# A change to a kernel

A Trainium2 kernel in raw Bass. Each change is traced through the code before it is run; then its result is given, and at the end why.

## The inputs

From the reference program:

~~~python
kernel_name = 'mk_decoder_postln_d1_seqx_r8_faa8b7'
~~~

The reference program's inputs, by name, type and shape:

~~~text
x: float32 [8, 256, 128]
ctx_1024: float32 [8, 256, 128]
L0_attn_ln_w: float32 [128]
L0_attn_ln_b: float32 [128]
L0_attn_W_in: float32 [128, 580]
L0_attn_dt_bias: float32 [4]
L0_attn_A_log: float32 [4]
L0_attn_D: float32 [4]
L0_attn_rms_w: float32 [256]
L0_attn_W_out: float32 [256, 128]
L0_xattn_Wq: float32 [128, 128]
L0_xattn_bq: float32 [128]
L0_xattn_Wk: float32 [128, 128]
L0_xattn_bk: float32 [128]
L0_xattn_Wv: float32 [128, 128]
L0_xattn_bv: float32 [128]
L0_xattn_Wo: float32 [128, 128]
L0_xattn_bo: float32 [128]
L0_ffn_gate_kernel: float32 [128, 8]
L0_ffn_w0: float32 [8, 128, 512]
L0_ffn_w1: float32 [8, 128, 512]
L0_ffn_wo: float32 [8, 512, 128]
~~~

## The kernel

This version passes the check below. Parts that the changes do not touch are left out, as marked.

~~~python
from contextlib import ExitStack
import itertools
import numpy as np
import concourse.bass as bass
from concourse import mybir
F32 = mybir.dt.float32
F32R = mybir.dt.float32r
I32 = mybir.dt.int32
U32 = mybir.dt.uint32
BF16 = mybir.dt.bfloat16
ACT = mybir.ActivationFunctionType
ALU = mybir.AluOpType
AX_X = mybir.AxisListType.X
P = 128
B = 8
S = 256
D = 128
NT = B * S // P
TPS = S // P
DI = 256
NS = 32
NH = 4
# ... lines 23 to 26 left out
AH = 16
HD = D // AH
# ... lines 29 to 33 left out
NPAIR = PAIRS_B * B
LEAD = 13
NE = 8
FF = 512
FC = FF // P
BANK = 512
TOPK = 2
T = B * S
SLOT_TILES = TOPK * T // P + NE - 1
LT = T // P
PAIRS = T * TOPK
FULL_BATCHES = (5, 7)
FULL_TILES = [-(-(b * S * TOPK - NE * (P - 1)) // P) for b in FULL_BATCHES]
LAST_PART = len(FULL_BATCHES)
PART_BATCHES = (*FULL_BATCHES, B)
TILE_GROUPS = [slice(t, u) for t, u in zip([0, *FULL_TILES], [*FULL_TILES, SLOT_TILES])]
ROW, ROW_CODE, ROW_WEIGHT = D + 2, D, D + 1
EXPERT_ROWS = T + P
SLOT_ROWS = P + NE * EXPERT_ROWS
W_HEAD, W_REST = 0, 2 * FF
UP_ALL = 4 * FF // FF
W_RING = NT * D // FF
PIECES = 2 * NE
XG, AHEAD = 8, 4
XT, TURNED_AHEAD, DOWN_LAG, HS = 3, 2, 3, 3
SCALE = 1.0 / float(np.sqrt(np.float32(HD)))
LEADS_IN = 33
FIRST_TILES, FIRST_PACE, PACE = 7, 3, 4
GROUP = 4
TURNED_SUMS = 2
END_TILES, END_BY_ACT = (0, 2, 6, 10, 14, 16), 12
END_LAST = len(END_TILES) - 2
# ... lines 66 to 72 stand in the diff
UNREAD_IN_MIX = {1: S, 4: S, 5: P, 8: 3 * P, 9: S, 13: 3 * P, 16: 3 * P, 17: 3 * P, 21: S, 24: 3 * P}
COLUMN_HALVES = (slice(0, P // 2), slice(P // 2, P))
def columns(*widths):
    ends = list(itertools.accumulate(widths))
    return [slice(e - w, e) for e, w in zip(ends, widths)], ends[-1]
(IDENT, W_IN, LN_W, LN_B, DT_BIAS), N_FIRST = columns(P, DIN, 1, 1, NH)
(W_K, W_V, B_Q, B_K, B_V), N_KV = columns(D, D, 1, 1, D)
(ROPE_CS, W_O_MIX, A_LOG), N_MIX = columns(2 * TPS * 2 * ROPE, 2 * D, NH)
(CAUSAL, BELOW, ABOVE, EXPERT_OFFSET, W_Q, W_O, B_O, D_SKIP, RMS_W, GATE, MASK, CODES, SPARE, IOTA, ROW_BASE, FULL_BASE), N_REST = columns(
    P, P, P, 1, D, D, D, NH, 2, NE, NE, B * TOPK * TPS, SLOT_TILES, SLOT_TILES, 1, 1)
Y_RING = 6
class Queue:
    def __init__(self, engine):
        self.engine, self.reached = engine, {}
    def wait_ge(self, sem, value):
        if self.reached.get(id(sem), 0) < value:
            self.engine.wait_ge(sem, value)
            self.reached[id(sem)] = value
class Own:
    def __init__(self, queue, sem):
        self.queue, self.sem, self.n = queue, sem, 0
    def step(self, instruction):
        instruction.then_inc(self.sem, 1)
        self.n += 1
    def settle(self):
        self.queue.wait_ge(self.sem, self.n)
class Bank:
    def __init__(self, queue):
        self.queue, self.sem, self.value = queue, None, 0
    def freed_at(self, sem, value):
# ... lines 103 to 106 left out
def tile_step(t):
    return FIRST_PACE * min(t, FIRST_TILES) + PACE * max(t - FIRST_TILES, 0) - LEADS_IN
def mixer_step(n):
    for stage, lag in LAGS:
        for b in range(B):
# ... lines 112 to 119 left out
def after_attention(n):
    for (stage, lag), sooner in zip(AFTER, SOONER):
        for b in range(B):
# ... lines 123 to 142 left out
SOON_FROM = B - 2
CHOSEN_BY_POOL = 3
COUNTED = PAIRS_B * FULL_BATCHES[0] + 1 + 15
END_HALVES = {
    0: (("silu_table",), ("weigh", NPAIR // 2 - 1, 0), ("split_x2", B - 2)),
    1: (("weigh", NPAIR // 2 - 1, 1), ("evacuate", B - 1, 1)),
    2: (("rank_chosen", B - 3), ("place_chosen", B - 3)),
    4: (("gate_top", B - 2), ("choose", B - 2)),
    5: (("divide", B - 1, 0),),
    6: (("divide", B - 1, 1),),
    7: (("rank_chosen", B - 2), ("place_chosen", B - 2)),
    9: (("turn_heads", B - 1),),
    10: (("count_tiles", 1),),
    11: (("out_project", B - 1),),
    12: (("rank_tiles", 1),),
    13: (("x2_norm", B - 1),),
    14: (("place_tiles", 1),),
    15: (("split_x2", B - 1),),
    17: (("gate_top", B - 1), ("choose", B - 1)),
    19: (("rank_chosen", B - 1), ("place_chosen", B - 1)),
# ... lines 163 to 188 left out
def expert_halves():
    for i in range(SLOT_TILES + DOWN_LAG):
        first, second = [], []
# ... lines 192 to 195 left out
        if i == SLOT_TILES:
            second.append(("turn_hidden", i - 1))
        if i >= DOWN_LAG:
            second.append(("down", i - DOWN_LAG))
        if i + TURNED_AHEAD < SLOT_TILES:
            second.append(("turn_x2", i + TURNED_AHEAD))
        if 1 <= i < SLOT_TILES:
            second.append(("turn_hidden", i - 1))
        yield first
        yield second
# ... lines 206 to 216 left out
def middle_order():
    piece = whole_pieces = 0
    for n in range(FIRST_STEP, NPAIR):
        quad, odd = divmod(n, 2)
        exps = n if 0 <= n < NPAIR else None
        maxima = n + LEAD if 0 <= n + LEAD < NPAIR else None
        if exps is not None or maxima is not None:
            yield "scores", exps, maxima
        if exps is not None:
            yield "exps", exps
        if maxima is not None:
            yield "maxima", maxima
        for stage, lag in (("split_maxima", SPLIT_LAG), ("maxima_out", ROWS_LAG)):
            b, late = divmod(n + LEAD + 1 - lag, PAIRS_B)
            if not late and 1 <= b <= B:
                yield stage, b - 1
        yield from (stage for stage in after_attention(n) if stage[0] in READY)
        weighed = quad - 1
        if 0 <= weighed < NPAIR // 2:
            yield "weigh", weighed, odd
            if odd and weighed % GR == GR // 2 - 1:
                yield "evacuate", weighed // GR, 0
        yield from (stage for stage in after_attention(n) if stage[0] not in READY)
        yield from mixer_step(n)
        b, second = divmod(n - KEYS_FROM, 2)
        if 0 <= b < B:
            yield ("keys_values" if second else "turn_context"), b
        if n == LAST_MIXER + 4:
            for i in range(W_RING):
                yield "load_weights", i
        elif n >= LAST_MIXER + 6 and piece + whole_pieces < PIECES + NE:
            if (n - LAST_MIXER) % 3 == 2:
                yield "load_down", whole_pieces
                whole_pieces += 1
            else:
                yield "split_weights", piece
                if W_RING <= piece + 2 < PIECES:
# ... lines 254 to 260 stand in the diff
        elif n % PAIRS_B == GR - 1:
            yield "unread_step", n
        if n in UNREAD_IN_MIX:
            yield "unread_in_mix", UNREAD_IN_MIX[n]
    for h, half_tile in enumerate(expert_halves()):
        yield from END_HALVES.get(h, ())
        if 0 <= h - CLEAR_FROM < NE:
            yield "clear_rows", h - CLEAR_FROM
        yield from half_tile
HALF_SET, ZO_SET, E_SET, ZEROS_SET, VALS_ONES, ROUTE_CONSTS, W_OUT_SET = 1, 3, 4, 5, 6, 10, 12
ONE_SET, SP_IN, DT_READY, A_READY, AV_ZERO = 1, 2, 3, 4, 5
SP_EXP, SP_LN, NEG_A_EXP, CS_SET, DEC_SET = 1, 2, 3, 4, 7
SUMS_MM, CS_T = 1, 2
USED, SELECTED, ADDRESSED = 6, 7, 8
RANKED, ADDRESSES = 5, 6
SIGNALS = (
    "consts_g steps_pe steps_v steps_a own_v "
    "var own_g rstd xn xn_t hT proj_mm proj dts rot ctx_t cT kv_mm key_hi key_lo split_hi split_lo valsb "
    "bc_t bcT score_mm score diff fall xdt skip xdec decay mat state_mm state off_mm "
    "y_mm y_sum y_gated sq yT_t yT rms_in rms out_mm r1 ln1_var ln1_in ln1 x1 x1_t x1T "
    "q_mm max_mm nmax nm_split nm_t nm_out exp_mm probs av_mm av_lo av_hi heads_t o_norm o_t oT wo_mm "
    "r2 ln2_var ln2_in ln2 x2 x2_t x2T rows_x2 gate_mm logit ge topped chosen rank_mm counted w_hi w_lo "
    "xg_t xT_hi xT_lo up_mm sil hid turn_mm hsT down_mm y_add "
    "end_var end_in end_scaled end_ln out_act out_dve"
).split()
ARRIVALS = (
    "rows0 rows1 rows2 rows3 ctx_g0 ctx_g1 w_first w_kv w_rest init_dram cs_out cs0 cs1 cs2 cs3 kw0 kw1 kr0 kr1 kr2 kr3 qw0 qw1 "
    "qr0 qr1 qr2 qr3 mr0 mr1 mr2 mr3 e0 e1 e2 e3 w_down slots0 slots1 g0 g1 g2 g3 g4 g5 g6 g7 "
    "y_out0 y_out1 y_out2 y_out3 y_out4 y_out5 out_done"
).split()
def build(nc, A, out):
    ctx = ExitStack()
    with ctx:
        def sb(name, shape, dt=F32):
            return ctx.enter_context(nc.sbuf_tensor(name, shape, dt))
        psum = ctx.enter_context(nc.psum_tensor("banks", [P, 8, BANK], F32))
        def bank(n, k=1):
            return psum[:, n, :] if k == 1 else psum[:, n:n + k, :].rearrange("p k n -> p (k n)")
        s = {name: ctx.enter_context(nc.semaphore(f"s_{name}")) for name in SIGNALS}
        a = {name: ctx.enter_context(nc.semaphore(f"a_{name}")) for name in ARRIVALS}
        TE, V, C, G = nc.tensor, nc.vector, nc.scalar, nc.gpsimd
        EXPS, MAXIMA, AV, MISC, Y_SUMS, MIX = bank(0, 2), bank(2, 2), bank(4), bank(5), bank(6), bank(7)
        first, kv, rest = sb("first", [P, N_FIRST]), sb("kv", [P, N_KV]), sb("rest", [P, N_REST])
        ident, w_in, dt_bias = first[:, IDENT], first[:, W_IN], first[:, DT_BIAS]
        wk, wv, bv = kv[:, W_K], kv[:, W_V], kv[:, B_V]
        causal, after, before = rest[:, CAUSAL], rest[:, BELOW], rest[:, ABOVE]
# ... lines 307 to 309 left out
        ctx_in = sb("ctx_in", [P, NT, D])
# ... lines 311 to 320 left out
        vals = sb("vals", [P, NT, AH, HD + 1])
        cT = sb("cT", [P, 2, S])
        x1 = sb("x1", [P, NT, D])
        avT = sb("avT", [P, 2 * BANK])
# ... lines 325 to 400 left out
        q_dram = nc.dram_tensor("q_dram", [B, P, NP, S], F32, kind="Internal").ap()
        k_dram = nc.dram_tensor("k_dram", [B, P, NP, S], F32, kind="Internal").ap()
        y_dram = nc.dram_tensor("y_dram", [PAIRS + Y_RING * P, D], F32, kind="Internal").ap()
        slots_dram = nc.dram_tensor("slots_dram", [SLOT_ROWS, ROW], F32, kind="Internal").ap()
        cs_dram = nc.dram_tensor("cs_dram", [NT * NH, P], F32, kind="Internal").ap()
        zo = avT[:, 0:2 * S].rearrange("p (i q) -> p i q", i=2)
        xn = x1
        bc = proj[:, :, 2 * DI:DZ].rearrange("p t (m n) -> p m t n", m=2)
        dts_flat = dts[:, :, :].rearrange("p t h -> p (t h)")
        work = ctx_in[:, :, :].rearrange("p t d -> p (t d)")
        early = probs_all[:, :, :, :, :].rearrange("p n j k q -> p (n j k q)")
        decays = [flat[:, 0:3 * NH * P].rearrange("p (r h l) -> p r h l", r=3, h=NH) for flat in (early, work)]
        split_k = early[:, 3 * NH * P:3 * NH * P + 4 * S].bitcast(F32R).rearrange("p (n i q) -> p n i q", n=2, i=2)
        yT = w_in[:, 0:TPS * 2 * P].rearrange("p (k c l) -> p k c l", k=TPS, c=2)
        x2T = cT[:, 1, :]
        x2 = x_in
        oT = r2_oT[:, S:2 * S]
        r2 = r2_oT[:, 0:S].rearrange("p (k d) -> p k d", k=TPS)
        w_raw = work.rearrange("p (r n) -> p r n", n=FF)
        y_slot = x1[:, 0:Y_RING, :]
        to_slots = x1[:, Y_RING, 0:SLOT_TILES]
        flat_q = scores_in[:, :, :, :].rearrange("p n r s -> p (n r s)")
        xg_end, xT_end = XG * ROW, XG * ROW + 2 * XT * D
        xg = flat_q[:, 0:xg_end].bitcast(F32).rearrange("p (n d) -> p n d", n=XG)
        xT = flat_q[:, xg_end:xT_end].rearrange("p (n i c) -> p n i c", n=XT, i=2)
        sil = work[:, 0:2 * FF].rearrange("p (n c) -> p n c", n=2)
        hid = work[:, 2 * FF:4 * FF].rearrange("p (n c) -> p n c", n=2)
        all_up = w_split[:, :, :].rearrange("p e n -> p (e n)")
        all_down = w_down[:, :, :].rearrange("p e n -> p (e n)")
        y_back = [x1[:, :, :],
                  vals[:, :, :, :].rearrange("p t h d -> p (t h d)")[:, 0:NT * D].rearrange("p (t d) -> p t d", d=D)]
        def probs(n):
# ... lines 433 to 438 stand in the diff
            return ap.rearrange("b (t p) d -> p (b t) d", p=P)
        def y_rows(k):
            return y_dram[Y_RING * P + k * T:Y_RING * P + (k + 1) * T].rearrange("(p t) d -> p t d", t=NT)
        def end_groups():
            for g in range(END_LAST + 1):
                yield g, slice(END_TILES[g], END_TILES[g + 1])
        W_FIRST, W_KV, W_REST_N = 16, 16, 16 * 2
        INIT = 16 * 3
        MAX_ROWS = 16
        def sums_turned(t):
            return (AV, MISC)[t]
        def second_slot(n):
            return n - LEAD > LAST_MIXER and (n - LEAD - LAST_MIXER) % 2 == 1
        def maxima_of(n):
            return bank(6, 2) if second_slot(n) else MAXIMA
        def up_bank(i, j):
            return bank(2 * ((i + 1) % 2) + j)
        def hidden_bank(i):
            return bank(4) if i < TURNED_ALONE else bank(4 + i % 2)
        def tile_sums(part):
            sums = bank(2) if part == 0 else MISC
            at = sums[0:1, P:P + 2 * P].rearrange("p (i c) -> p i c", i=2)[:, :, 0:len(range(SLOT_TILES)[TILE_GROUPS[part]])]
            return sums[:, 0:1], at
        def tile_counts(part):
            if part:
                return count[:, :], used_s[:, :]
            return bank(2)[:, 2 * NE:3 * NE], bank(2)[:, NE:NE + 1]
        def tile_ready(i):
            return 3 * sum(i >= n for n in FULL_TILES) + ADDRESSED
        def shared(i):
            y, turned = bank(6 + i % 2)[:, 0:D], bank(6 + i % 2)[:, D:2 * D]
# ... lines 470 to 475 left out
        def sync_program():
# ... lines 477 to 484 left out
            load_tiles(ctx_in, "ctx_1024", 0, 8, a["ctx_g0"])
            load_tiles(ctx_in, "ctx_1024", 8, 8, a["ctx_g1"])
            SY.dma_start(rest[:, :], A["rest"]).then_inc(a["w_rest"], 16)
            q.wait_ge(s["consts_g"], ZO_SET)
            for i, dram in enumerate((q_dram, k_dram)):
                SY.dma_start(dram.rearrange("b p c q -> p c b q")[:, 3],
                             zo[:, i, :].unsqueeze(1).to_broadcast([P, B, S])).then_inc(a["init_dram"], 16)
            q.wait_ge(s["consts_g"], ZEROS_SET)
            SY.dma_start(slots_dram[0:P, :], zeros[:, :]).then_inc(a["init_dram"], 16)
            def keys_values(b):
                slot = b % 2
                head, rest = (split_k[:, slot, i, :].bitcast(F32) for i in range(2))
                q.wait_ge(s["key_hi"], b + 1)
                SY.dma_start(k_dram[b, :, 0:3:2, :], head.unsqueeze(1).to_broadcast([P, 2, S])).then_inc(a[f"kw{slot}"], 16)
                q.wait_ge(s["key_lo"], b + 1)
                SY.dma_start(k_dram[b, :, 1, :], rest).then_inc(a[f"kw{slot}"], 16)
            def query(b):
                slot = b % 2
                head, rest = (split_qk[:, slot, i, :].bitcast(F32) for i in range(2))
                q.wait_ge(s["split_hi"], b + 1)
                q.wait_ge(s["split_lo"], b + 1)
                SY.dma_start(q_dram[b, :, 0:2, :], head.unsqueeze(1).to_broadcast([P, 2, S])).then_inc(a[f"qw{slot}"], 16)
                SY.dma_start(q_dram[b, :, 2, :], rest).then_inc(a[f"qw{slot}"], 16)
# ... lines 508 to 552 left out
            def mixer_left():
                q.wait_ge(s["x1"], NT)
                q.wait_ge(s["q_mm"], B)
                q.wait_ge(a["qw0"], 32 * B // 2)
                q.wait_ge(a["qw1"], 32 * B // 2)
# ... lines 558 to 570 left out
            for order in (front_order, middle_order):
                for stage, *at in order():
                    if stage in stages:
                        stages[stage](*at)
            all_scattered(q)
            for g, tt in end_groups():
                SY.dma_start(y_back[0][:, tt, :], y_rows(0)[:, tt, :]).then_inc(end_rows(g), 16)
            for g, tt in end_groups():
                q.wait_ge(s["out_act"], min(tt.stop, END_BY_ACT))
                q.wait_ge(s["out_dve"], tt.stop - END_BY_ACT)
                SY.dma_start(tiles(out)[:, tt, :], x2[:, tt, :]).then_inc(a["out_done"], 16)
            q.wait_ge(a["out_done"], 16 * (END_LAST + 1))
        def tensor_program():
            q = Queue(nc.tensor)
            misc, mix_bank = Bank(q), Bank(q)
            misc.freed_at(s["fall"], TURNED_SUMS)
            def turn_normed(t):
                slot = t % 2
                q.wait_ge(a["w_first"], W_FIRST)
                q.wait_ge(s["xn"], t + 1)
                q.wait_ge(s["hT"], t - 1)
                TE.transpose(bank(slot)[:, 0:P], xn[:, t, :], ident).then_inc(s["xn_t"], 1)
            def project(t):
                slot = t % 2
                pb = bank(2 + 2 * slot, 2)
                q.wait_ge(s["hT"], t + 1)
                q.wait_ge(s["proj"], t - 1)
                q.wait_ge(s["dts"], t - 1)
                TE.matmul(pb[:, 0:BANK], hT[:, slot, :], w_in[:, 0:BANK], start=True, stop=True)
                TE.matmul(pb[:, BANK:DIN], hT[:, slot, :], w_in[:, BANK:DIN], start=True, stop=True).then_inc(s["proj_mm"], 1)
# ... lines 601 to 618 stand in the diff
                q.wait_ge(s["rot"], GROUP // TPS * (g + 1))
                q.wait_ge(s["proj"], NT)
                q.wait_ge(s["dts"], NT)
                for i in range(2):
                    m = TE.transpose(bank(g)[:, i * P:(i + 1) * P],
                                     rot[:, i, GROUP * g:GROUP * (g + 1), :].rearrange("p t n -> p (t n)"), ident)
                m.then_inc(s["bc_t"], 1)
            def unread(k, n=S):
                q.wait_ge(s["proj"], NT)
                q.wait_ge(s["dts"], NT)
                for _ in range(k):
                    TE.matmul(bank(5)[:, 0:n], ident, w_in[:, 0:n], start=True, stop=True)
            def sums():
                q.wait_ge(s["steps_v"], A_READY)
                a_flat = a_raw[:, :, :].rearrange("p t h -> p (t h)")
                TE.matmul(bank(6)[0:NT * NH, 0:P], a_flat, causal, start=True, stop=True)
                TE.matmul(bank(7)[:, 0:NT * NH], after, a_flat, start=True, stop=True).then_inc(s["steps_pe"], 1)
                unread(1, P)
                q.wait_ge(s["steps_a"], CS_SET)
                TE.transpose(bank(6)[:, P:P + NT * NH], cs_rows[:, :], ident[0:NT * NH, 0:NT * NH]).then_inc(s["steps_pe"], 1)
                unread(1, P)
                q.wait_ge(s["steps_a"], CS_SET + 2)
                for t in range(TURNED_SUMS):
                    for h in range(NH):
                        m = TE.transpose(sums_turned(t)[:, h * P:(h + 1) * P], cs[:, t, h:h + 1].to_broadcast([P, P]), ident)
                    m.then_inc(s["steps_pe"], 1)
            def unread_step(n):
# ... lines 646 to 655 stand in the diff
                    TE.matmul(MIX[:, 0:S], ident, kv[:, 0:S], start=True, stop=True)
                    return
                if n > ALL_MAXIMA:
                    q.wait_ge(s["nmax"], NPAIR)
                    TE.matmul(MAXIMA[:, BANK:BANK + S], ident, kv[:, 0:S], start=True, stop=True)
                    return
                q.wait_ge(s["steps_v"], AV_ZERO)
                for _ in range(1 + (n > 4 and n % PAIRS_B < GR)):
                    TE.matmul(AV[:, S:2 * S], ident, kv[:, 0:S], start=True, stop=True)
            def unread_in_mix(width):
                mix_bank.wait()
                TE.matmul(MIX[:, 0:width], ident, kv[:, 0:width], start=True, stop=True)
            def score_tiles():
                q.wait_ge(s["bcT"], NT // GROUP)
                for t in range(NT):
                    at, g = in_group(t)
                    m = TE.matmul(bank(t % GROUP)[:, g * P:(g + 1) * P], bcT[at, g, 0, :], bcT[at, g, 1, :],
                                  start=True, stop=True, tile_position=(at.start, 0))
                m.then_inc(s["score_mm"], 1)
            def mix_matrix(t):
                b, k = divmod(t, TPS)
                if k == 0:
                    at, _ = in_group(t + 1)
                    q.wait_ge(s["steps_a"], DEC_SET)
                    q.wait_ge(s["xdec"], b + 1)
                    mix_bank.wait()
                    TE.matmul(MIX[at, 0:DI], rot[:, 0, t, :], xdec[:, b % 2].rearrange("p h c -> p (h c)"),
                              start=True, stop=True, tile_position=(0, at.start)).then_inc(s["state_mm"], 1)
                    mix_bank.freed_at(s["state"], b + 1)
            def mix(t):
# ... lines 686 to 701 left out
            def turn_mixed(b):
# ... lines 703 to 706 left out
                for k in range(TPS):
                    for c in range(2):
                        m = TE.transpose(MIX[:, (2 * k + c) * P:(2 * k + c + 1) * P], y[:, bb, k, c * P:(c + 1) * P], ident)
# ... lines 710 to 720 left out
            def turn_x1(b):
                q.wait_ge(s["x1"], TPS * b + 2)
                mix_bank.wait()
                for k in range(TPS):
                    m = TE.transpose(MIX[:, k * P:(k + 1) * P], x1[:, TPS * b + k, :], ident)
                m.then_inc(s["x1_t"], 1)
                mix_bank.freed_at(s["x1T"], b + 1)
            def query(b):
                mix_bank.wait()
                q.wait_ge(s["x1T"], b + 1)
                TE.matmul(MIX[:, S:2 * S], wq[:, :], x1T[:, :], start=True, stop=True).then_inc(s["q_mm"], 1)
                mix_bank.freed_at(s["split_lo"], b + 1)
            def maximum(n, k, i):
                b, pr = divmod(n, PAIRS_B)
                ring, (r, half) = b % RING, divmod(pr, 2)
                j = 2 * half + i
                rows_j = slice(32 * j, 32 * j + 32)
                return TE.matmul(maxima_of(n)[:, i * BANK + k * S:i * BANK + (k + 1) * S],
                                 queries[rows_j, ring, r, k * P:(k + 1) * P], keys[rows_j, ring, r, :],
                                 start=True, stop=True, tile_position=(32 * j, 0))
            def exponent(n, k, i):
                b, pr = divmod(n, PAIRS_B)
                ring, (r, half) = b % RING, divmod(pr, 2)
                j = 2 * half + i
                rows_j = slice(32 * j, 32 * j + 32)
                return TE.matmul(EXPS[:, i * BANK + k * S:i * BANK + (k + 1) * S],
                                 keys[rows_j, ring, r, k * P:(k + 1) * P], queries[rows_j, ring, r, :],
                                 start=True, stop=True, tile_position=(32 * j, 0))
            def scores(n, later):
                if later is not None:
# ... lines 751 to 756 stand in the diff
                        q.wait_ge(s["y_sum"], NT)
                        mix_bank.wait()
                    q.wait_ge(s["score"], GROUP)
                if n is not None:
                    b = n // PAIRS_B
                    q.wait_ge(a[f"mr{b % RING}"], MAX_ROWS * (b // RING + 1))
                    q.wait_ge(s["probs"], n)
                    q.wait_ge(s["valsb"], NT)
                    q.wait_ge(s["key_lo"], B)
                for k in range(TPS):
                    for i in range(2):
                        last = k == TPS - 1 and i == 1
                        if n is not None:
                            m = exponent(n, k, i)
                            if last:
                                m.then_inc(s["exp_mm"], 1)
                        if later is not None:
                            m = maximum(later, k, i)
                            if last:
                                m.then_inc(s["max_mm"], 1)
            def maxima_out(b):
                q.wait_ge(s["nm_split"], 2 * (b + 1))
                misc.wait()
                for k in range(TPS):
                    m = TE.transpose(MISC[0:2 * AH, k * P:(k + 1) * P],
                                     nm_parts[:, k].rearrange("p j i r -> p (j i r)").bitcast(F32), ident)
                m.then_inc(s["nm_t"], 1)
                misc.freed_at(s["nm_out"], b + 1)
            def weigh(quad, k):
# ... lines 786 to 791 left out
                for j in range(GJ):
                    m = TE.matmul(AV[32 * j:32 * j + HD + 1, r % 2 * S:(r % 2 + 1) * S],
                                  vals[:, TPS * b + k, GR * j + r, :], probs(2 * quad + j // 2)[:, j % 2, k, :],
# ... lines 795 to 797 left out
            def divide(b, half):
# ... lines 799 to 801 left out
                for g in range(4):
                    m = TE.transpose(MISC[:, g * P:(g + 1) * P], avT[:, g * S + half * P:g * S + (half + 1) * P], ident)
                m.then_inc(s["heads_t"], 1)
                misc.freed_at(s["o_norm"], TPS * b + half + 1)
            def turn_heads(b):
                q.wait_ge(s["o_norm"], TPS * b + 2)
                misc.wait()
                for k in range(TPS):
                    m = TE.transpose(MISC[:, k * P:(k + 1) * P], o_sb[:, k, :], ident)
# ... lines 811 to 822 left out
            def split_x2(b):
                misc.wait()
                if b < B - 2:
                    unread(2)
                q.wait_ge(s["x2"], TPS * b + 2)
                for k in range(TPS):
                    m = TE.transpose(MISC[:, k * P:(k + 1) * P], x2[:, TPS * b + k, :], ident)
# ... lines 830 to 871 left out
            def turn_x2(i):
# ... lines 873 to 876 left out
                TE.transpose(shared(i)[1], xg[:, i % XG, 0:D], ident).then_inc(s["xg_t"], 1)
# ... lines 878 to 895 left out
            def turn_hidden(i):
                slot = i % 2
                q.wait_ge(s["hid"], i + 1)
                q.wait_ge(s["av_lo"], B)
                q.wait_ge(s["av_hi"], B)
# ... lines 901 to 903 left out
                for c in range(FC):
                    m = TE.transpose(hidden_bank(i)[:, c * P:(c + 1) * P], hid[:, slot, c * P:(c + 1) * P], ident)
# ... lines 906 to 922 left out
                          turn_x1=turn_x1, query=query, scores=scores, maxima_out=maxima_out, weigh=weigh,
                          divide=divide, turn_heads=turn_heads, out_project=out_project, split_x2=split_x2,
                          gate_top=gate_top, rank_chosen=rank_chosen, rank_tiles=rank_tiles, place_tiles=place_tiles,
                          turn_x2=turn_x2, expert_of=expert_of, up=up, turn_hidden=turn_hidden, down=down)
            for stage, *at in middle_order():
                if stage in middle:
                    middle[stage](*at)
        def vector_program():
            q = Queue(nc.vector)
            own = Own(q, s["own_v"])
            def norm_inputs(g):
                tt = range(4 * g, 4 * g + 4)
                q.wait_ge(a[f"rows{g}"], 16)
                for t in tt:
                    own.step(V.bn_stats(stats[:, t, :], x_in[:, t, :]))
                own.settle()
                for t in tt:
                    V.bn_aggr(mv[:, t, :], stats[:, t, :]).then_inc(s["var"], 1)
                if g:
                    return
                q.wait_ge(s["rstd"], 1)
                for t in tt:
                    V.tensor_scalar(xn[:, t, :], x_in[:, t, :], mv[:, t, 0:1], rstd[:, t:t + 1],
                                    ALU.subtract, ALU.mult).then_inc(s["xn"], 1)
            def project(t):
                q.wait_ge(s["proj"], t + 1)
                q.wait_ge(a["w_first"], W_FIRST)
                pb = bank(2 + 2 * (t % 2), 2)
                V.tensor_tensor(dts[:, t, :], pb[:, DZ:DIN], dt_bias[:, :], ALU.add).then_inc(s["dts"], 1)
# ... lines 952 to 964 stand in the diff
                cos, sin = (rope_cs[:, i, :].rearrange("p (t m n) -> p m t n", t=TPS, m=2) for i in range(2))
                q.wait_ge(s["proj"], TPS * b + 2)
                q.wait_ge(a["w_rest"], W_REST_N)
                q.wait_ge(s["rot"], b)
                for e in range(2):
                    own.step(V.tensor_tensor(rsc[:, :, :, e::2], bc[:, :, tt, 1 - e:ROPE:2], sin[:, :, :, e::2], ALU.mult))
                own.step(V.tensor_tensor(rot[:, :, tt, 0:ROPE], bc[:, :, tt, 0:ROPE], cos, ALU.mult))
                own.step(V.tensor_copy(rot[:, :, tt, ROPE:NS], bc[:, :, tt, ROPE:NS]))
                own.settle()
                V.tensor_tensor(rot[:, :, tt, 0:ROPE], rot[:, :, tt, 0:ROPE], rsc[:, :, :, :], ALU.add).then_inc(s["rot"], 1)
            def softplus():
                q.wait_ge(s["dts"], NT)
                V.scalar_tensor_tensor(sp_d[:, :], dts_flat, -1.0, dts_flat, ALU.mult, ALU.min).then_inc(s["steps_v"], 1)
                q.wait_ge(s["steps_a"], SP_EXP)
                own.step(V.tensor_scalar(sp_d[:, :], sp_e[:, :], 1.0, -1.0, ALU.add, ALU.add))
                own.settle()
                own.step(V.tensor_single_scalar(sp_q[:, :], sp_d[:, :], 0.0, ALU.is_equal))
                own.settle()
                q.wait_ge(s["steps_a"], SP_LN)
                own.step(V.tensor_tensor(sp_l[:, :], sp_l[:, :], sp_q[:, :], ALU.add))
                own.step(V.tensor_tensor(sp_d[:, :], sp_d[:, :], sp_q[:, :], ALU.add))
                own.settle()
                own.step(V.reciprocal(sp_q[:, :], sp_d[:, :]))
                own.settle()
                own.step(V.tensor_tensor(sp_l[:, :], sp_l[:, :], sp_q[:, :], ALU.mult))
                own.settle()
                own.step(V.tensor_tensor(sp_l[:, :], sp_l[:, :], sp_e[:, :], ALU.mult))
                own.settle()
                V.scalar_tensor_tensor(dts_flat, dts_flat, 0.0, sp_l[:, :], ALU.max, ALU.add).then_inc(s["steps_v"], 1)
# ... lines 994 to 997 left out
            def score_tiles():
                q.wait_ge(s["score_mm"], 1)
                for j in range(GROUP):
                    V.tensor_tensor(scores[:, j::GROUP, :], bank(j).rearrange("p (g l) -> p g l", l=P),
# ... lines 1002 to 1050 left out
            def query(b):
                slot = b % 2
                q.wait_ge(s["split_hi"], b + 1)
                V.scalar_tensor_tensor(split_qk[:, slot, 1, :], MIX[:, S:2 * S], kv[:, B_Q],
                                       split_qk[:, slot, 0, :].bitcast(F32), ALU.add, ALU.subtract).then_inc(s["split_lo"], 1)
# ... lines 1056 to 1063 left out
            def evacuate(b, half):
                if half:
# ... lines 1066 to 1068 left out
                    V.tensor_copy(avT[:, BANK:], AV).then_inc(s["av_hi"], 1)
            def divide(b, half):
# ... lines 1071 to 1073 left out
                own.step(V.reciprocal(rec[:, :].rearrange("p (r j) -> p r j", r=GR), av[:, :, :, HD]))
                own.settle()
                q.wait_ge(s["o_t"], b)
                V.tensor_tensor(o_sb[:, half, :].rearrange("p (j r d) -> p r j d", r=GR, d=HD), av[:, :, :, 0:HD],
                                rec[:, :].rearrange("p (r j) -> p r j", r=GR).unsqueeze(3).to_broadcast([P, GR, GJ, HD]),
# ... lines 1079 to 1117 left out
            def rank_chosen(b):
                codes = rest[:, CODES].rearrange("p (b n) -> p b n", b=B)
# ... lines 1120 to 1178 left out
            def up(i):
                slot = i % 2
                q.wait_ge(s["sil"], i + 1)
                q.wait_ge(s["turn_mm"], i - 1)
                V.tensor_tensor(hid[:, slot, :], sil[:, slot, :], up_bank(i, 1), ALU.mult).then_inc(s["hid"], 1)
# ... lines 1184 to 1218 left out
                own.settle()
                for t in range(tt.start, tt.stop):
                    own.step(V.bn_aggr(mv[:, t, :], stats[:, t, :]))
                own.settle()
                V.tensor_scalar(rs_u[:, tt], mv[:, tt, 1], 1.0, 4 * 1e-5, ALU.mult, ALU.add).then_inc(s["end_var"], 1)
                if g < END_LAST:
                    V.tensor_scalar(end_mean[:, tt], mv[:, tt, 0], -1.0, None, ALU.mult).then_inc(s["end_in"], 1)
            for t in range(END_BY_ACT, NT):
                if t < END_TILES[END_LAST]:
                    q.wait_ge(s["end_scaled"], END_LAST)
                else:
                    q.wait_ge(s["end_ln"], END_LAST + 1)
                V.tensor_scalar(x2[:, t, :], x2[:, t, :], mv[:, t, 0:1], rstd[:, t:t + 1],
                                ALU.subtract, ALU.mult).then_inc(s["out_dve"], 1)
        def scalar_program():
            q = Queue(nc.scalar)
            C.dma_start(first[:, :], A["first"]).then_inc(a["w_first"], 16)
            C.dma_start(kv[:, :], A["kv"]).then_inc(a["w_kv"], 16)
            C.preload_act_table_set("silu_and_others")
            def turn_normed(t):
                slot = t % 2
                q.wait_ge(s["xn_t"], t + 1)
                q.wait_ge(a["w_first"], W_FIRST)
                q.wait_ge(s["proj_mm"], t - 1)
                C.activation(hT[:, slot, :], bank(slot)[:, 0:P], ACT.Identity,
                             bias=first[:, LN_B], scale=first[:, LN_W]).then_inc(s["hT"], 1)
            def project(t):
                q.wait_ge(s["proj_mm"], t + 1)
                C.activation(proj[:, t, :], bank(2 + 2 * (t % 2), 2)[:, 0:DZ], ACT.Silu).then_inc(s["proj"], 1)
# ... lines 1248 to 1260 stand in the diff
                q.wait_ge(s["steps_v"], ONE_SET)
                C.activation(sp_e[:, :], sp_d[:, :], ACT.Exp).then_inc(s["steps_a"], 1)
                q.wait_ge(s["steps_a"], SP_EXP)
                C.activation(sp_l[:, :], sp_e[:, :], ACT.Ln, bias=one[:, :]).then_inc(s["steps_a"], 1)
                q.wait_ge(a["w_rest"], W_REST_N)
                C.activation(neg_a[:, :], neg_a[:, :], ACT.Exp).then_inc(s["steps_a"], 1)
            def turn_bc(g):
                q.wait_ge(s["bc_t"], g + 1)
                C.activation(bcT[:, g].rearrange("p i l -> p (i l)"), bank(g)[:, 0:2 * P], ACT.Identity).then_inc(s["bcT"], 1)
            def sums():
                q.wait_ge(s["steps_pe"], SUMS_MM)
                C.activation(cs_rows[:, :], bank(6)[0:NT * NH, 0:P], ACT.Identity).then_inc(s["steps_a"], 1)
                C.activation(dec[:, :, :].rearrange("p t h -> p (t h)"), bank(7)[:, 0:NT * NH], ACT.Exp).then_inc(s["steps_a"], 1)
                q.wait_ge(s["steps_pe"], CS_T)
                turned = bank(6)[:, P:P + NT * NH]
                C.activation(cs[:, :, :].rearrange("p t h -> p (t h)"), turned, ACT.Identity).then_inc(s["steps_a"], 1)
                C.activation(ecs[:, :, :].rearrange("p t h -> p (t h)"), turned, ACT.Exp).then_inc(s["steps_a"], 1)
            def mix_exps(t):
                wide = cs_wide[:, t % 4].rearrange("p h l -> p (h l)")
                if t < TURNED_SUMS:
                    q.wait_ge(s["steps_pe"], CS_T + t + 1)
                    for h in range(NH):
                        fall = C.activation(cs_wide[:, t, h, :], sums_turned(t)[:, h * P:(h + 1) * P], ACT.Relu,
                                            scale=-1.0, bias=cs[:, t, h:h + 1])
                    fall.then_inc(s["fall"], 1)
                else:
                    q.wait_ge(s["diff"], t + 1 - TURNED_SUMS)
                    C.activation(wide, wide, ACT.Relu, scale=-1.0).then_inc(s["fall"], 1)
                q.wait_ge(s["fall"], t + 1)
                q.wait_ge(s["y_mm"], t - 2)
                if t >= EARLY_TILES:
                    q.wait_ge(s["ctx_t"], B)
                C.activation(decay_of(t).rearrange("p h l -> p (h l)"), wide,
                             ACT.Exp, scale=-1.0).then_inc(s["decay"], 1)
            def mix_matrix(t):
                b, k = divmod(t, TPS)
                if k == 0:
# ... lines 1298 to 1300 left out
                    C.activation(state[at, :], MIX[at, 0:DI], ACT.Identity).then_inc(s["state"], 1)
            def mix_square(t):
# ... lines 1303 to 1306 left out
                C.activation(ysq[:, :], y[:, b % 2, k, :], ACT.Square, accum_out=ss[:, b % 2, k:k + 1]).then_inc(s["sq"], 1)
            def turn_mixed(b):
                q.wait_ge(s["yT_t"], b + 1)
                q.wait_ge(s["out_mm"], b)
                C.activation(yT[:, :, :, :].rearrange("p k c l -> p (k c l)"), MIX, ACT.Identity).then_inc(s["yT"], 1)
            def turn_x1(b):
                q.wait_ge(s["x1_t"], b + 1)
                q.wait_ge(s["q_mm"], b)
                C.activation(x1T[:, :], MIX[:, 0:S], ACT.Identity).then_inc(s["x1T"], 1)
            def query(b):
                slot = b % 2
                q.wait_ge(s["q_mm"], b + 1)
                q.wait_ge(a[f"qw{slot}"], 32 * (b // 2))
                C.activation(split_qk[:, slot, 0, :], MIX[:, S:2 * S], ACT.Identity, bias=kv[:, B_Q]).then_inc(s["split_hi"], 1)
            def maxima_out(b):
# ... lines 1322 to 1324 left out
                C.activation(nm_rows[:, :], MISC[0:2 * AH, 0:S], ACT.Identity).then_inc(s["nm_out"], 1)
            def exps(n):
# ... lines 1327 to 1329 left out
                for r in range(2):
                    q.wait_ge(a[f"kw{r}"], 32 * B // 2)
                C.activation(probs(n).rearrange("p j k q -> p (j k q)"), EXPS, ACT.Exp,
                             scale=SCALE).then_inc(s["probs"], 1)
            def evacuate(b, half):
                if half == 0:
# ... lines 1336 to 1338 left out
                    C.activation(avT[:, 0:BANK], AV, ACT.Identity).then_inc(s["av_lo"], 1)
            def turn_heads(b):
                q.wait_ge(s["o_t"], b + 1)
                q.wait_ge(s["wo_mm"], b)
                C.activation(oT, MISC[:, 0:S], ACT.Identity).then_inc(s["oT"], 1)
            def split_x2(b):
                q.wait_ge(s["x2_t"], b + 1)
                q.wait_ge(s["gate_mm"], b)
                C.activation(x2T[:, :], MISC[:, 0:S], ACT.Identity).then_inc(s["x2T"], 1)
                q.wait_ge(s["x2"], TPS * (b + 1))
                q.wait_ge(a[f"slots{b % 2}"], 16 * TOPK * TPS * (b // 2))
                C.activation(rows[:, b % 2, :, :, 0:D], x2[:, TPS * b:TPS * b + TPS, :].unsqueeze(1).to_broadcast([P, TOPK, TPS, D]),
                             ACT.Identity).then_inc(s["rows_x2"], 1)
            def split_weights(n):
                e, i = divmod(n, 2)
                q.wait_ge(a[f"e{n % W_RING}"], 16 * (n // W_RING + 1))
                C.activation(w_split[:, e, W_HEAD + i * FF:W_HEAD + (i + 1) * FF], w_raw[:, n % W_RING, :],
                             ACT.Identity).then_inc(s["w_hi"], 1)
            def silu_table():
                C.preload_act_table_set("silu_and_others")
            def turn_x2(i):
                q.wait_ge(s["xg_t"], i + 1)
                q.wait_ge(s["up_mm"], i - XT + 1)
                C.activation(xT[:, i % XT, 0, :], shared(i)[1], ACT.Identity).then_inc(s["xT_hi"], 1)
            def up(i):
                slot = i % 2
                q.wait_ge(s["up_mm"], i + 1)
                q.wait_ge(s["hid"], i - 1)
                C.activation(sil[:, slot, :], up_bank(i, 0), ACT.Silu).then_inc(s["sil"], 1)
            def turn_hidden(i):
                slot = i % 2
                q.wait_ge(s["turn_mm"], i + 1)
                q.wait_ge(s["down_mm"], i - HS + 1)
                C.activation(hsT[:, i % HS, :], hidden_bank(i), ACT.Identity).then_inc(s["hsT"], 1)
# ... lines 1373 to 1384 left out
            for g, tt in end_groups():
                C.dma_start(y_back[1][:, tt, :], y_rows(1)[:, tt, :]).then_inc(end_rows(g), 16)
            for g, tt in end_groups():
# ... lines 1388 to 1390 left out
                for t in range(tt.start, min(tt.stop, END_BY_ACT)):
                    C.activation(x2[:, t, :], x2[:, t, :], ACT.Identity, scale=rstd[:, t:t + 1],
                                 bias=end_mean[:, t:t + 1]).then_inc(s["out_act"], 1)
        def pool_program():
# ... lines 1395 to 1499 left out
            G.memset(vals[:, :, :, HD:HD + 1], 1.0).then_inc(s["consts_g"], 1)
# ... lines 1501 to 1531 left out
def shape_constants():
# ... lines 1533 to 1535 left out
    row_of = T * (n // TPS) + TPS * np.arange(B)[:, None] + n % TPS
    slot = np.arange(SLOT_TILES)[None, :]
    same = np.ones((P, 1))
    tables = [(CAUSAL, i <= j), (BELOW, i > j), (ABOVE, i < j), (EXPERT_OFFSET, i // LT * FF), (ROW_BASE, P + i // LT * EXPERT_ROWS + P * (i % LT)),
              (FULL_BASE, 2 * P - 1 + i // LT * EXPERT_ROWS + P * (i % LT)),
              (MASK, i // LT == np.arange(NE)[None, :]),
              (CODES, Y_RING * P + NT * i + row_of.reshape(1, -1)), (SPARE, i + P * (slot % Y_RING)), (IOTA, same * slot)]
# ... lines 1543 to 1555 left out
def arrays_of(inputs):
# ... lines 1557 to 1561 left out
    arrays["kv"] = packed(N_KV, [(W_K, w["L0_xattn_Wk"].T), (W_V, w["L0_xattn_Wv"].T), (B_Q, w["L0_xattn_bq"][:, None]),
                                 (B_K, w["L0_xattn_bk"][:, None]), (B_V, w["L0_xattn_bv"])])
# ... lines 1564 to 1569 left out
def kernel(**inputs):
# ... lines 1571 to 1575 left out
    out = nc.dram_tensor("out", (B, S, D), F32, kind="ExternalOutput").ap()
# ... lines 1577 to 1579 left out
~~~

## The check

Each version is built for the chip and then run in the instruction-level simulator with its race detector on. The run must end, and the outputs must be finite and agree with the reference within bounds. A version can fail by a data race, a semaphore race, a deadlock, NaN or inf, wrong values, a read of memory that it has not written, or a refusal by the build. The simulator fills memory that was never written with NaN and refuses most reads of bytes that still belong to an earlier tile.

## Change 1, to the kernel above

~~~diff
--- before.py
+++ after.py
@@ -66,7 +66,8 @@
 LAGS = (('load_queries', 12), ('query', 11), ('turn_x1', 10), ('mix_norm', 9), ('mix_residual', 7), ('mix_project', 7), ('turn_mixed', 6))
 TILE_LAGS = (('mix_square', 5), ('mix', 3), ('mix_matrix', 0), ('mix_exps', -1), ('scale_inputs', -5), ('mask_decays', -3), ('load_sums', -10))
 ALL_MAXIMA = NPAIR - LEAD
-KEYS_FROM = -LEADS_IN
+KEYS_FROM = -LEADS_IN - 1
+KEYS_LAST = KEYS_FROM + 2 * B - 1
 EARLY_TILES = 7
 FIRST_STEP, UNREAD_FROM = -LEADS_IN - 10, -LEADS_IN
 SPLIT_LAG, ROWS_LAG = 0, 3
@@ -254,7 +255,7 @@
                     yield "load_weights", piece + 2
                 piece += 1
         yield from tiles_step(n)
-        if 0 <= b < B and second:
+        if KEYS_FROM <= n <= KEYS_LAST:
             pass
         elif UNREAD_FROM <= n < 4 and n != 2 or n >= ALL_MAXIMA - 1:
             yield "unread_step", n
@@ -433,6 +434,10 @@
             return probs_all[:, n % 4]
         def decay_of(t):
             return decays[t >= EARLY_TILES][:, t % 3]
+        def context_bank(b):
+            return bank(2 * (b % 2))
+        def key_bank(b):
+            return bank(2 * (b % 2) + 1)
         def in_group(t):
             return slice(32 * (t % GROUP), 32 * (t % GROUP) + NS), t // GROUP
         def tiles(ap):
@@ -601,18 +606,18 @@
             def turn_context(b):
                 q.wait_ge(a[f"ctx_g{b // 4}"], 16)
                 q.wait_ge(s["score"], GROUP)
-                q.wait_ge(s["valsb"], TPS * b)
-                for k in range(TPS):
-                    m = TE.transpose(bank(0)[:, k * P:(k + 1) * P], ctx_in[:, TPS * b + k, :], ident)
+                q.wait_ge(s["valsb"], TPS * (b - 1))
+                for k in range(TPS):
+                    m = TE.transpose(context_bank(b)[:, k * P:(k + 1) * P], ctx_in[:, TPS * b + k, :], ident)
                 m.then_inc(s["ctx_t"], 1)
             def keys_values(b):
                 slot = b % 2
                 q.wait_ge(s["cT"], b + 1)
                 q.wait_ge(a["w_kv"], W_KV)
-                q.wait_ge(s["key_lo"], b)
-                TE.matmul(bank(1)[:, 0:S], wk[:, :], cT[:, slot, :], start=True, stop=True).then_inc(s["kv_mm"], 1)
-                for k in range(TPS):
-                    m = TE.matmul(bank(0)[:, S + k * P:S + (k + 1) * P], cT[:, slot, k * P:(k + 1) * P], wv[:, :],
+                q.wait_ge(s["key_lo"], b - 1)
+                TE.matmul(key_bank(b)[:, 0:S], wk[:, :], cT[:, slot, :], start=True, stop=True).then_inc(s["kv_mm"], 1)
+                for k in range(TPS):
+                    m = TE.matmul(context_bank(b)[:, S + k * P:S + (k + 1) * P], cT[:, slot, k * P:(k + 1) * P], wv[:, :],
                                   start=True, stop=True)
                 m.then_inc(s["kv_mm"], 1)
             def turn_bc(g):
@@ -646,10 +651,9 @@
                 if n < 0:
                     q.wait_ge(s["score"], GROUP)
                     q.wait_ge(a["w_kv"], W_KV)
-                    if n >= -LEAD:
-                        q.wait_ge(s["valsb"], NT)
+                    q.wait_ge(s["valsb"], NT)
                     for _ in range(1 + (n >= -9)):
-                        TE.matmul((EXPS if n >= -LEAD else MAXIMA[:, BANK:])[:, 0:S], ident, kv[:, 0:S], start=True, stop=True)
+                        TE.matmul(EXPS[:, 0:S], ident, kv[:, 0:S], start=True, stop=True)
                     return
                 if n in (ALL_MAXIMA - 1, ALL_MAXIMA):
                     q.wait_ge(s["nmax"], NPAIR - 1)
@@ -751,6 +755,8 @@
                     b = later // PAIRS_B
                     q.wait_ge(a[f"qr{b % RING}"], 64 * (b // RING + 1))
                     q.wait_ge(a[f"kr{b % RING}"], 64 * (b // RING + 1))
+                    q.wait_ge(s["valsb"], NT)
+                    q.wait_ge(s["key_lo"], B)
                     slots = 2 if later - LEAD > LAST_MIXER else 1
                     q.wait_ge(s["nmax"], later - slots + 1)
                     if second_slot(later):
@@ -952,13 +958,13 @@
             def keys_values(b):
                 slot = b % 2
                 q.wait_ge(s["key_hi"], b + 1)
-                V.scalar_tensor_tensor(split_k[:, slot, 1, :], bank(1)[:, 0:S], kv[:, B_K],
+                V.scalar_tensor_tensor(split_k[:, slot, 1, :], key_bank(b)[:, 0:S], kv[:, B_K],
                                        split_k[:, slot, 0, :].bitcast(F32), ALU.add, ALU.subtract).then_inc(s["key_lo"], 1)
                 q.wait_ge(s["kv_mm"], 2 * b + 2)
                 q.wait_ge(s["consts_g"], VALS_ONES)
                 for k in range(TPS):
                     V.tensor_tensor(
-                        vals[:, TPS * b + k, :, 0:HD], bank(0)[:, S + k * P:S + (k + 1) * P].rearrange("p (h d) -> p h d", d=HD),
+                        vals[:, TPS * b + k, :, 0:HD], context_bank(b)[:, S + k * P:S + (k + 1) * P].rearrange("p (h d) -> p h d", d=HD),
                         bv[:, :].rearrange("p (h d) -> p h d", d=HD), ALU.add).then_inc(s["valsb"], 1)
             def rotate(b):
                 tt = slice(TPS * b, TPS * b + TPS)
@@ -1248,13 +1254,13 @@
             def turn_context(b):
                 q.wait_ge(s["ctx_t"], b + 1)
                 q.wait_ge(s["kv_mm"], 2 * (b - 1))
-                C.activation(cT[:, b % 2, :], bank(0)[:, 0:S], ACT.Identity).then_inc(s["cT"], 1)
+                C.activation(cT[:, b % 2, :], context_bank(b)[:, 0:S], ACT.Identity).then_inc(s["cT"], 1)
             def keys_values(b):
                 slot = b % 2
                 q.wait_ge(s["kv_mm"], 2 * b + 1)
                 q.wait_ge(a["w_kv"], W_KV)
                 q.wait_ge(a[f"kw{slot}"], 32 * (b // 2))
-                C.activation(split_k[:, slot, 0, :], bank(1)[:, 0:S], ACT.Identity, bias=kv[:, B_K]).then_inc(s["key_hi"], 1)
+                C.activation(split_k[:, slot, 0, :], key_bank(b)[:, 0:S], ACT.Identity, bias=kv[:, B_K]).then_inc(s["key_hi"], 1)
             def softplus():
                 C.preload_act_table_set("natural_log_exp_and_others")
                 q.wait_ge(s["steps_v"], SP_IN)
~~~

### Trace

1. Diff hunks, in order.
- Constants: `KEYS_FROM` goes from -33 to -34, and `KEYS_LAST` is -34 + 16 - 1 = -19.
- `middle_order`: the step without an unread matmul is chosen by `KEYS_FROM <= n <= KEYS_LAST`, not by `second`.
- Helpers: `context_bank` gives bank 0 or 2, `key_bank` bank 1 or 3.
- TensorE `turn_context` and `keys_values`: alternating banks, and waits on `valsb` and `key_lo` one batch looser.
- `unread_step` for n < 0: always waits `valsb` >= NT and always writes bank 0.
- `scores`: `valsb` >= NT and `key_lo` >= B are added before maxima.
- VectorE and ScalarE `keys_values`, ScalarE `turn_context`: reads move to the alternating banks.

2. Batch to step. `turn_context(b)` falls at n = -34 + 2b and `keys_values(b)` at n = -33 + 2b. For b = 0 these are -34 and -33, for b = 4 they are -26 and -25, and for b = 7 they are -20 and -19. The loop starts at `FIRST_STEP` = -43, so nine steps, -43 to -35, come before any key work.

3. Is a context bank overwritten while still read? `turn_context(b)` waits `valsb` >= 2(b - 1). VectorE adds two per batch, so this means batches 0 to b - 2 are done. At b = 2 it waits for 2, batch 0 done, and writes bank 0. At b = 7 it waits for 12, batch 5 done, and writes bank 2. ScalarE's read of columns 0:S is covered because TensorE waited `cT` >= b + 1 before that batch's value matmuls. The context bank closes.

4. Key bank: `q.wait_ge(s["key_lo"], b - 1)` means batches through b - 2. At b = 3 the value is 2 and bank 3 was last used by batch 1. `key_lo` itself follows `key_hi`, so both readers are done. While ScalarE reads the key bank after `kv_mm` = 2b + 1, TensorE writes the context bank. The PSUM page of the Trainium skill makes two engines in one bank and quadrant a collision; these are different banks.

5. Do `cT` and `split_k` still suffice? ScalarE waits `kv_mm` >= 2(b - 1) before rewriting `cT[:, b % 2, :]`, so b - 2 has been consumed. `split_k` slots wait on `kw{slot}` >= 32(b // 2), whose second DMA followed `key_lo`. Both buffers had two slots already.

6. Initial contents of banks 0 to 3: `score_tiles` used all four, and `turn_context` waits `score` >= GROUP, so batch 1 in banks 2 and 3 is safe too. At the other end, maxima at n = -13 write banks 2 and 3, last used by batch 7. The added `valsb` 16 and `key_lo` 8 cover both. Exponents at n = 0 have the same two waits for banks 0 and 1.

7. The `work` alias of `ctx_in`: decays of tile 7 and later wait `ctx_t` >= B on ScalarE. Tile 7 has `tile_step` 21 - 33 = -12, so its `mix_exps` comes around n = -13, after -20. No cycle there.

8. The new unconditional wait: at which n is `unread_step` with n < 0 emitted? The second branch, `UNREAD_FROM <= n < 4`, gives -18 to -1 once the key range is skipped. At -18 the value 16 is reachable: VectorE's `keys_values(7)` sits in step -19, and TensorE has issued its part of it.

9. The chain has a third branch, not bounded below: `elif n % PAIRS_B == GR - 1: yield "unread_step", n`. The lines defining `PAIRS_B` and `GR` are left out, but uses fix them. `weigh` covers four heads per `quad`, with lanes at partitions 32j and `probs(2 * quad + j // 2)`, so GJ = 4 and a pair holds two heads. With AH = 16 there are `PAIRS_B` = 8 pairs per batch. `GR * j + r` over 16 heads gives GR = 4, agreeing with `weighed // GR` as the batch of a quad. The test is n % 8 == 3.

10. Run over -43 to -35: Python remainders are -43: 5, -42: 6, -41: 7, -40: 0, -39: 1, -38: 2, -37: 3, -36: 4, -35: 5. At n = -37 neither earlier branch holds: -37 is below `KEYS_FROM` = -34, below `UNREAD_FROM` = -33, and not >= 50. So `unread_step(-37)` is emitted to TensorE.

11. What did that call need before the change? n < 0, and `n >= -LEAD` was false for -37, so only `score` and `w_kv` were waited and the matmul wrote bank 3. After the change it executes `q.wait_ge(s["valsb"], NT)`, value 16. `Queue` drops a wait for 16 only if that value was already reached by a wait, and no earlier `valsb` wait exists in the printed order.

12. Can `valsb` reach 16 meanwhile? Its only printed increment is in VectorE's `keys_values`, after `kv_mm` >= 2b + 2. `kv_mm` comes from TensorE's `keys_values(0)` at n = -33, behind the blocked wait on the same queue. `ctx_t` likewise comes from `turn_context(0)` at n = -34. TensorE waits for VectorE, which waits for TensorE. The head of the `middle` dictionary is left out; the printed `unread_step(n)` function takes the argument this stage yields and handles n < 0, so nothing printed filters the call.

13. Weighing: the bank rotation is ordered on every access traced, with no race in steps 3 to 6. The moved `valsb` wait is met at n = -37, before the first context transpose, on every schedule. The forecast is that TensorE never passes it and the run cannot end. The remaining doubt is in the left-out constants and dictionary head.

Verdict before the run: it deadlocks (chance of passing: 9 in 100).

### Result

The version deadlocked.

~~~text
DeadlockException: Deadlock detected!
simulate(): machine quiescent with 22 timeline(s) still parked — deadlock:
  core 0 I-1188: parked on SemWait { wait: SyncWait { sync_type: semaphore, id: 122, ant_name: Some("s_valsb"), wait_mode: sem_ge_imm, wait_value: Some(16), wait_reg: None }, receive_overhead_ns: 29 }
  core 0 I-5980: parked on SemWait { wait: SyncWait { sync_type: semaphore, id: 118, ant_name: Some("s_key_hi"), wait_mode: sem_ge_imm, wait_value: Some(1), wait_reg: None }, receive_overhead_ns: 7 }
  core 0 I-68: parked on SemWait { wait: SyncWait { sync_type: semaphore, id: 118, ant_name: Some("s_key_hi"), wait_mode: sem_ge_imm, wait_value: Some(1), wait_reg: None }, receive_overhead_ns: 0 }
  core 0 I-7480: parked on SemWait { wait: SyncWait { sync_type: semaphore, id: 115, ant_name: Some("s_ctx_t"), wait_mode: sem_ge_imm, wait_value: Some(1), wait_reg: None }, receive_overhead_ns: 8 }
  core 0 I-8423: parked on SemWait { wait: SyncWait { sync_type: semaphore, id: 138, ant_name: Some("s_y_sum"), wait_mode: sem_ge_imm, wait_value: Some(1), wait_reg: None }, receive_overhead_ns: 35 }
[cut]
~~~

## Trying a fix

Steps 9 to 12 found this fault. I-1188, parked on `s_valsb` at 16, matches the unconditional `valsb` >= NT of `unread_step(-37)`. The `s_ctx_t` and `s_key_hi` waits for 1 fit batch 0's key work behind it. The message is cut. Only calls after `KEYS_LAST` may require that wait.

~~~diff
--- before.py
+++ after.py
@@ -652,5 +652,6 @@
                     q.wait_ge(s["score"], GROUP)
                     q.wait_ge(a["w_kv"], W_KV)
-                    q.wait_ge(s["valsb"], NT)
+                    if n > KEYS_LAST:
+                        q.wait_ge(s["valsb"], NT)
                     for _ in range(1 + (n >= -9)):
                         TE.matmul(EXPS[:, 0:S], ident, kv[:, 0:S], start=True, stop=True)
~~~

At n = -37 only `score` and `w_kv` are awaited, as before the change. The matmul then writes bank 0, whose score readers `score` >= GROUP covers, and `turn_context(0)` follows on the same queue. Calls from n = -18 keep the `valsb` wait, after TensorE has issued all key work. The new risk is bank 0 in place of bank 3 at -37; the larger one is a fault in left-out stages that the deadlock hid. Passing is likely. Chance of passing: 88 in 100.

The patched version passed the check.

The pass confirms that dropping the `valsb` wait at n = -37 cures the deadlock with no added order; the patched version was not run on a chip. The alternating banks and the wait from n = -18 on are kept, so nothing of the change's aim is given up. By the same reasoning, bounding the branch `elif n % PAIRS_B == GR - 1:` so that it skips n = -37 would also remove the blocked wait, at the cost of that early matmul; this was not run.

## Why change 1 failed

The rule comes from the code: a wait cannot need an increment that depends on later instructions of its own queue. Before the change `if n >= -LEAD:` kept these lines clear of it, since -37 lies below -13. A chip would hang too (not run); the Trainium skill's page on debugging hangs lists unsatisfiable semaphore waits as a cause.

The trace in hindsight. The forecast was right, and steps 9 to 12 decided it. Step 9 inferred `PAIRS_B` = 8 and GR = 4 from uses because their definitions are left out, and step 12 relied on the unprinted head of the `middle` dictionary. The reported deadlock and the pass of the patched version support both. That pass also agrees with the bank ordering of steps 3 to 6, but proves nothing about a chip.

To carry over. When a guarded semaphore wait in a filler instruction becomes unconditional, list every step that emits the filler, including unbounded modulo branches, and check that the earliest one comes after the work on its own queue that leads to the awaited increments.
